# A change to a kernel

A Trainium2 kernel in Tile for eight cores. Each change is traced through the code before it is run; then its result is given, and at the end why.

## The inputs

From the reference program:

~~~python
kernel_name = 'mk_seq_postln_d2_jaxref_r8_e1020f'
~~~

The reference program's inputs, by name, type and shape, before any split over the cores:

~~~text
L0_attn_x: bfloat16 [16, 512, 128]
L0_attn_k1: bfloat16 [16, 128]
L0_attn_k2: bfloat16 [16, 128]
L0_attn_k3: bfloat16 [16, 128]
L0_attn_a1: bfloat16 [16, 64, 1]
L0_attn_a2: bfloat16 [16, 64, 1]
L0_attn_b1: bfloat16 [16, 64, 1]
L0_attn_b2: bfloat16 [16, 64, 1]
L0_attn_c: bfloat16 [16, 64, 1]
L0_attn_value_weight: bfloat16 [16, 128, 64]
L0_attn_output_weight: bfloat16 [16, 128, 64]
L0_ffn_Wr: bfloat16 [128, 8]
L0_ffn_br: bfloat16 [8]
L0_ffn_W1: bfloat16 [8, 128, 256]
L0_ffn_b1: bfloat16 [8, 256]
L0_ffn_W2: bfloat16 [8, 256, 128]
L0_ffn_b2: bfloat16 [8, 128]
L1_attn_Wqkv: bfloat16 [384, 128]
L1_attn_Wout: bfloat16 [128, 128]
L1_attn_Wpos: bfloat16 [16, 4]
L1_attn_coeffs: bfloat16 [4, 101]
L1_ffn_gate_w: bfloat16 [8, 128]
L1_ffn_shared_gate: bfloat16 [256, 128]
L1_ffn_shared_up: bfloat16 [256, 128]
L1_ffn_shared_down: bfloat16 [128, 256]
L1_ffn_r_gate: bfloat16 [8, 256, 128]
L1_ffn_r_up: bfloat16 [8, 256, 128]
L1_ffn_r_down: bfloat16 [8, 128, 256]
~~~

## The kernel

This version passes the check below. Parts that the changes do not touch are left out, as marked.

~~~python
import numpy as np
import concourse.bass as bass
from concourse import mybir
BF = mybir.dt.bfloat16
FH = mybir.dt.float16
F32 = mybir.dt.float32
ACT = mybir.ActivationFunctionType
OP = mybir.AluOpType
AX = mybir.AxisListType
class Clock:
    def __init__(self):
        self.busy, self.dep, self.done = {}, 0.0, 0.0
    def op(self, eng, cost):
        t = max(self.busy.get(eng, 0.0), self.dep) + cost
        self.busy[eng] = t
        self.done = max(self.done, t + 0.2)
        return t
class Engine:
    def __init__(self, real, name, clock):
        self.real, self.name, self.clock = real, name, clock
    def cost(self, call, aps):
        n = max(int(np.prod(a.shape[1:])) for a in aps)
# ... lines 23 to 26 left out
        if self.name == "G":
            return 0.98 if n < 16 else n * (0.0004 if call == "memset" else 0.00196) + 0.06
        if call == "bn_stats":
            return 0.2
        wide = any(a.dtype == F32 for a in aps)
        rate = 960 if wide else (1920 if call == "tensor_tensor" else 3840)
        return n / rate + 0.065
    def __getattr__(self, call):
        f = getattr(self.real, call)
        def g(*args, **kw):
            aps = [a for a in list(args) + list(kw.values()) if hasattr(a, "shape") and hasattr(a, "dtype")]
            if self.name == "T":
                aps = [kw.get("rhs", aps[0])]
            if call != "dma_start":
                self.clock.op(self.name, self.cost(call, aps))
            return f(*args, **kw)
        return g
def input_shard_spec():
    c8 = ("core_a", "core_b", "hbm")
    return {
        "L0_attn_x": (c8, None, None),
        "L0_attn_a1": (c8, None, None),
        "L0_attn_a2": (c8, None, None),
        "L0_attn_b1": (c8, None, None),
        "L0_attn_b2": (c8, None, None),
        "L0_attn_c": (c8, None, None),
    }
def _pos_matrix():
    proto = np.linspace(0.0, 1.0, 64).astype(np.float32)
    d = np.abs(np.arange(-511, 513))
    d[-1] = 511
    rel = d.astype(np.float32) / np.float32(511)
    idx = np.clip(np.round(rel * np.float32(63)).astype(np.int64), 0, 63)
    m = np.zeros((64, 1024), np.float32)
    for t in range(64):
        k = idx - t
        m[t] = np.where(k >= 0, proto[np.maximum(k, 0)], 0.0)
    return m.astype(np.float16)
def kernel(tc, ins, outs):
    nc = tc.nc
    out = outs[0]
    Q = nc.sync
    clock = Clock()
    V, S, G, T = (Engine(e, n, clock) for e, n in ((nc.vector, "V"), (nc.scalar, "S"), (nc.gpsimd, "G"), (nc.tensor, "T")))
    with (
# ... lines 72 to 75 left out
        tc.tile_pool(name="dr", bufs=1, space=bass.MemoryType.DRAM) as drp,
    ):
        def const(shape, dt, name):
            return cst.tile(shape, dt, name=name, tag=name)
        def work(shape, dt, name, bufs=2):
            return wrk.tile(shape, dt, name=name, tag=name, bufs=bufs)
        def pw(shape, dt, name):
            return ps.tile(shape, dt, name=name, tag="w", bufs=2)
        def pq(shape, dt, name):
            return ps.tile(shape, dt, name=name, tag="qk", bufs=2)
        def py(shape, dt, name):
            return ps.tile(shape, dt, name=name, tag="y", bufs=1)
        def pv(shape, dt, name):
            return ps.tile(shape, dt, name=name, tag="pv", bufs=1)
        class Stream:
            def __init__(self, name, big, y, gx=(), gh=()):
                self.n, self.big, self.y = name, big, y
                self.gx, self.gh = gx, gh
                self.p = pq if big else pw
            def w(self, shape, dt, name, bufs=1):
                return wrk.tile(shape, dt, name=name, tag=name + self.n, bufs=bufs)
        ident = const([128, 128], BF, "ident")
        iotf = wrk.tile([128, 512], F32, name="iotf", tag="th", bufs=2)
        tri = const([128, 512], BF, "tri")
        identh = const([128, 128], FH, "identh")
        ones1 = const([128, 128], BF, "ones1")
        iw = const([128, 4, 8], F32, "iw")
        pcol = const([128, 1], F32, "pcol")
        mhalf = const([128, 4], F32, "mhalf")
        cblk = const([128, 2], FH, "cblk")
        warm = const([128, 1], F32, "warm")
        b1p = const([128, 256], BF, "b1p")
        b2 = const([128, 128], BF, "b2")
# ... lines 109 to 112 left out
        def consts():
            G.memset(ident[:], 1.0)
            G.affine_select(out=ident[:], in_=ident[:], pattern=[[-1, 128]], compare_op=OP.is_equal, fill=0.0, base=0, channel_multiplier=1)
            G.iota(iotf[:], [[1, 512]], base=0, channel_multiplier=0, allow_small_or_imprecise_dtypes=True)
            G.memset(tri[:], 1.0)
            G.affine_select(out=tri[:], in_=tri[:], pattern=[[1, 512]], compare_op=OP.is_ge, fill=0.0, base=0, channel_multiplier=-1)
            G.iota(iw[:], [[0, 4], [-1, 8]], base=8, channel_multiplier=0, allow_small_or_imprecise_dtypes=True)
            G.iota(pcol[:], [[0, 1]], base=8, channel_multiplier=-1, allow_small_or_imprecise_dtypes=True)
            V.memset(warm[:], 0.0)
            S.activation(warm[:], warm[:], ACT.Sin)
            V.memset(ones1[:], 1.0)
            V.memset(mhalf[:], -0.5)
            V.memset(cblk[:], 0.0)
            V.memset(b1p[:], 0.0)
            V.memset(b2[:], 0.0)
            V.tensor_copy(identh[:], ident[:])
            V.tensor_reduce(rm[:], ident[:].rearrange("p (h d) -> p h d", h=16), AX.X, OP.add)
            V.tensor_copy(rmb[:], rm[:])
        xin = ins["L0_attn_x"]
# ... lines 132 to 135 left out
        owr = wrk.tile([128, 16, 64], BF, name="owr", tag="sl", bufs=2)
# ... lines 137 to 139 left out
        pm = wrk.tile([64, 1024], FH, name="pm", tag="th", bufs=2)
# ... lines 141 to 143 left out
        def first_loads():
            for i, n in enumerate(("a1", "b1", "a2", "b2", "c")):
                Q.dma_start(out=sraw[i : i + 1, :], in_=ins["L0_attn_" + n].rearrange("h p o -> o (h p)"))
            Q.dma_start(out=xb[0][:], in_=xin[0].rearrange("(t p) w -> p t w", p=128))
            Q.dma_start(out=vw[:], in_=ins["L0_attn_value_weight"].rearrange("h w a -> w h a"))
            for i in range(3):
                Q.dma_start(out=kraw[16 * i : 16 * i + 16, :], in_=ins[f"L0_attn_k{i + 1}"][:, :])
            Q.dma_start(out=xb[1][:], in_=xin[1].rearrange("(t p) w -> p t w", p=128))
            Q.dma_start(out=owr[:], in_=ins["L0_attn_output_weight"].rearrange("h w a -> w h a"))
        def small_loads():
            G.dma_start(out=cf[:], in_=ins["L1_attn_coeffs"][:, 0:64])
            G.dma_start(out=wpT[:], in_=ins["L1_attn_Wpos"].rearrange("h f -> f h"), allow_slow_non_contiguous=True)
            G.dma_start(out=pm[:], in_=posm[:, :])
            G.dma_start(out=wr[:], in_=ins["L0_ffn_Wr"][:, :])
            G.dma_start(out=br[:], in_=ins["L0_ffn_br"][None, :])
            G.dma_start(out=b1r, in_=ins["L0_ffn_b1"][:, :])
            G.dma_start(out=b2[0:8, :], in_=ins["L0_ffn_b2"][:, :])
# ... lines 161 to 165 left out
        graw = wrk.tile([128, 9, 2, 128], BF, name="graw", tag="ev", bufs=2)
        uraw = wrk.tile([128, 9, 2, 128], BF, name="uraw", tag="ev", bufs=2)
        draw = const([128, 9, 128, 2], BF, "draw")
        def load_w():
            Q.dma_start(out=w1[:], in_=ins["L0_ffn_W1"].rearrange("e d (p c) -> d e p c", c=2))
            Q.dma_start(out=w2[:], in_=ins["L0_ffn_W2"].rearrange("e (p c) d -> p e c d", c=2))
            Q.dma_start(out=wqr[:], in_=ins["L1_attn_Wqkv"].rearrange("(k p) d -> p k d", p=128))
            Q.dma_start(out=wor[:], in_=ins["L1_attn_Wout"][:, :])
            Q.dma_start(out=gwr[:], in_=ins["L1_ffn_gate_w"][:, :])
        def load_ffn1():
            Q.dma_start(out=graw[:, 0:8], in_=ins["L1_ffn_r_gate"].rearrange("e (p c) h -> p e c h", c=2))
            Q.dma_start(out=graw[:, 8], in_=ins["L1_ffn_shared_gate"].rearrange("(p c) h -> p c h", c=2))
            Q.dma_start(out=uraw[:, 0:8], in_=ins["L1_ffn_r_up"].rearrange("e (p c) h -> p e c h", c=2))
            Q.dma_start(out=uraw[:, 8], in_=ins["L1_ffn_shared_up"].rearrange("(p c) h -> p c h", c=2))
            Q.dma_start(out=draw[:, 0:8], in_=ins["L1_ffn_r_down"].rearrange("e h (p c) -> h e p c", c=2))
            Q.dma_start(out=draw[:, 8], in_=ins["L1_ffn_shared_down"].rearrange("h (p c) -> h p c", c=2))
        def evac(dst, src, eng):
            if eng is S:
                S.copy(dst, src)
            else:
                eng.tensor_copy(dst, src)
        def transposes(dst, srcs, ncol, eng=(V,), scale=None):
            n = len(srcs)
            for i in range(0, n, 4):
                m = min(4, n - i)
                p = pq([128, 4, ncol], BF, "tps")
                for j in range(m):
                    T.transpose(p[:, j, :], srcs[i + j], ident[0:ncol, 0:ncol])
                yield
                e = eng[(i // 4) % len(eng)]
                if scale is None:
                    evac(dst[:, i : i + m, :], p[:, 0:m, :], e)
                elif e is S:
                    S.activation(dst[:, i : i + m, :], p[:, 0:m, :], ACT.Copy, scale=scale)
                else:
                    e.tensor_scalar(dst[:, i : i + m, :], p[:, 0:m, :], scale, None, OP.mult)
        kT = const([128, 48], BF, "kT")
        owT = const([128, 8, 128], BF, "owT")
        def prep_ow():
            v = wrk.tile([128, 64, 16], BF, name="owp", tag="sl", bufs=2)
            G.tensor_copy(v[:], owr[:].rearrange("w h a -> w a h"))
            return transposes(owT, [v[:, 8 * k : 8 * k + 8, :].rearrange("p a h -> p (a h)") for k in range(8)], 128, (S,))
        eb = const([128, 16, 896], BF, "eb")
        LIMIT = 72.0
        fdr = drp.tile([16, 1024], BF, name="fdr")
        fdb = drp.tile([16, 1024], F32, name="fdb")
        bmax = const([16, 2], F32, "bmax")
        room = const([16, 1], F32, "room")
        wc = const([64, 16], FH, "wc")
        def prep_pos():
            wps = pw([64, 16], F32, "wps")
            T.matmul(wps[:], lhsT=cf[:], rhs=wpT[:], start=True, stop=True)
            V.tensor_copy(wc[:], wps[:])
            fsb = wrk.tile([16, 1024], BF, name="fsb", tag="hr", bufs=1)
            for i in range(2):
                fps = pw([16, 512], F32, "fps")
                T.matmul(fps[:], lhsT=wc[:], rhs=pm[:, 512 * i : 512 * i + 512], start=True, stop=True)
                S.activation(fsb[:, 512 * i : 512 * i + 512], fps[:], ACT.Exp)
            Q.dma_start(out=fdr[:], in_=fsb[:])
        def prep_room():
            fps = pq([16, 2, 512], F32, "fps2")
            for i in range(2):
                T.matmul(fps[:, i, :], lhsT=wc[:], rhs=pm[:, 512 * i : 512 * i + 512], start=True, stop=True)
            yield
            for i in range(2):
                raw = wrk.tile([16, 512], F32, name="fraw", tag="th", bufs=2)
                S.copy(raw[:], fps[:, i, :])
                yield
                Q.dma_start(out=fdb[:, 512 * i : 512 * i + 512], in_=raw[:])
                V.tensor_reduce(bmax[:, i : i + 1], raw[:], AX.X, OP.max, apply_absolute_value=True)
            V.tensor_tensor(room[:], bmax[:, 0:1], bmax[:, 1:2], OP.max)
            V.tensor_scalar(room[:], room[:], -1.0, LIMIT, OP.mult, OP.add)
            V.tensor_scalar(room[:], room[:], 0.0, float(8.0 ** 0.5), OP.max, OP.mult)
            V.tensor_tensor(room[:], room[:], room[:], OP.mult)
        def load_eb():
            for h in range(16):
                a = fdr[h, 0:1023]
                src = bass.AP(a.tensor, a.offset, [[1, 128], [1, 896]])
                Q.dma_start(out=eb[:, h, :], in_=src)
        wT = const([128, 4, 128], BF, "wT")
        gwT = const([128, 8], BF, "gwT")
        def prep_attn1():
            p = pq([128, 4, 128], BF, "tps")
            for j in range(3):
                T.transpose(p[:, j, :], wqr[:, j, :], ident[:])
            T.transpose(p[:, 3, :], wor[:], ident[:])
            S.copy(wT[:], p[:])
            p2 = pq([128, 8], BF, "gwp")
            T.transpose(p2[:], gwr[:], ident[0:8, 0:8])
            S.copy(gwT[:], p2[:])
            yield
        gT = const([128, 18, 128], BF, "gT")
        uT = const([128, 18, 128], BF, "uT")
        dT = const([128, 18, 128], BF, "dT")
        def prep_ffn1():
            while "l0" not in ready:
                yield
            yield from transposes(gT, [graw[:, i // 2, i % 2, :] for i in range(18)], 128, (V, S))
            yield from transposes(uT, [uraw[:, i // 2, i % 2, :] for i in range(18)], 128, (V, S))
            yield from transposes(dT, [draw[:, i // 2, :, i % 2] for i in range(18)], 128, (V, S), scale=0.5)
            yield from prep_room()
        def layernorm(c, s, o, nt, eng, mp=None, run_=False):
            st = c.w([128, 4, 6], F32, "st")
            mv = c.w([128, 4, 2], F32, "mv")
            rs = c.w([128, 4], F32, "rs")
            nm = c.w([128, 4], F32, "nm")
            ve = c.w([128, 4], F32, "ve")
            for t in range(nt):
                V.bn_stats(st[:, t, :], s[:, t, :])
                if t % 2:
                    yield
            for t in range(nt):
                V.bn_aggr(mv[:, t, :], st[:, t, :])
            if mp is None:
                V.tensor_scalar(ve[:, 0:nt], mv[:, 0:nt, 1], 1e-5, None, OP.add)
            else:
                V.tensor_tensor(ve[:, 0:nt], mv[:, 0:nt, 1], mp[1][:, 0:nt], OP.mult)
                V.tensor_scalar(ve[:, 0:nt], ve[:, 0:nt], 1e-5, None, OP.add)
            G.tensor_tensor(rs[:, 0:nt], ve[:, 0:nt], mhalf[:, 0:nt], OP.pow)
            yield
            yield
            if mp is not None:
                V.tensor_tensor(rs[:, 0:nt], rs[:, 0:nt], mp[0][:, 0:nt], OP.mult)
            if S in eng:
                V.scalar_tensor_tensor(nm[:, 0:nt], mv[:, 0:nt, 0], -1.0, rs[:, 0:nt], OP.mult, OP.mult)
            for t in range(nt):
                e = eng[t % len(eng)]
                if e is S:
                    S.activation(o[:, t, :], s[:, t, :], ACT.Identity, scale=rs[:, t : t + 1], bias=nm[:, t : t + 1])
                else:
                    e.tensor_scalar(o[:, t, :], s[:, t, :], mv[:, t, 0:1], rs[:, t : t + 1], OP.subtract, OP.mult)
                if t % 2:
                    yield
        def transpose_x(c, dst, src, idn, dt, nt=4, eng=V):
            p = c.p([128, 4, 128], dt, "xtp")
            for t in range(nt):
                T.transpose(p[:, t, :], src[:, t, :], idn[:])
            yield
            evac(dst[:, 0 : 128 * nt].rearrange("p (t n) -> p t n", t=nt), p[:, 0:nt, :], eng)
        def xt_tile(c, name, dt):
            return wrk.tile([128, 512], dt, name=name, tag="xT" + c.n, bufs=2)
        vst = [wrk.tile([128, 4, 64, 16], BF, name=f"vs{b}", tag=("xm", "vs1")[b], bufs=1) for b in range(2)]
        vs = [[vst[b][:, t] for t in range(4)] for b in range(2)]
        x0T = [const([128, 512], BF, f"x0T{b}") for b in range(2)]
        x2T = [const([128, 512], FH, f"x2T{b}") for b in range(2)]
        zs = [const([128, 4, 48], F32, f"zs{b}") for b in range(2)]
        def l0x(c, b):
            xT = x0T[b]
            run(transpose_x(c, xT, xb[b], ident, BF, eng=S if b == 0 else V))
            yield
            z = c.p([128, 4, 48], F32, "z")
            for t in range(4):
                T.matmul(z[:, t, :], lhsT=xT[:, 128 * t : 128 * t + 128], rhs=kT[:], start=True, stop=True)
            V.tensor_copy(zs[b][:, :, 0:16], z[:, :, 0:16])
            V.tensor_scalar(zs[b][:, :, 16:48], z[:, :, 16:48], 20.0, -20.0, OP.min, OP.max)
            V.tensor_tensor(zc[b][:, 1], zs[b][:, :, 16:32], zs[b][:, :, 32:48], OP.subtract)
            yield
        def l0v(c, b, engines):
            xT = x0T[b]
            for t in range(4):
                p = c.p([128, 16, 64], F32, "vp")
                for h in (0, 8):
                    T.matmul(p[:, h : h + 8, :], lhsT=xT[:, 128 * t : 128 * t + 128], rhs=vw[:, h : h + 8, :], start=True, stop=True)
                evac(vs[b][t], p[:].rearrange("p h a -> p a h"), engines[t])
                yield
        zc = [const([128, 2, 4, 16], F32, f"zc{b}") for b in range(2)]
        cr = [const([128, 2, 4, 16], BF, f"cr{b}") for b in range(2)]
        p2c = const([128, 4, 8, 2], F32, "p2c")
        def l0c(b, gv):
            z = zs[b][:, :, 0:16].rearrange("p t (r h) -> p t r h", h=2)
            for t in range(4):
                V.tensor_tensor(zc[b][:, 0, t].rearrange("p (r h) -> p r h", h=2), z[:, t], gv[:, 0, t], OP.add)
            V.tensor_scalar(zc[b][:, 0], zc[b][:, 0], 20.0, -20.0, OP.min, OP.max)
            if b == 0:
                V.tensor_scalar(p2c[:].rearrange("p t r h -> p r t h"), gv[:, 1].rearrange("p t r h -> p r t h"), 20.0, -20.0, OP.min, OP.max)
            V.tensor_tensor(zc[b][:, 1], zc[b][:, 1], p2c[:].rearrange("p t r h -> p t (r h)"), OP.subtract)
            S.activation(cr[b][:], zc[b][:], ACT.Exp)
        class L0b:
            def __init__(self, b, y):
                self.b = b
                tag, n = (("msk", 1), ("pr", 6))[b]
                if b == 0:
                    cva = wrk.tile([128, 4, 64, 16], BF, name="cv", tag=tag, bufs=n)
                    self.cvs = [cva[:, t] for t in range(4)]
                else:
                    self.cvs = [wrk.tile([128, 64, 16], BF, name=f"cv{t}", tag=tag, bufs=n)[:] for t in range(4)]
                self.yf, self.o, self.p = y, {}, {}
            def den(self):
                c = cr[self.b]
                self.dp = pw([128, 4, 16], F32, "den")
                for t in range(4):
                    for u in range(t):
                        T.matmul(self.dp[:, t, :], lhsT=ones1[:], rhs=c[:, 0, u, :], start=(u == 0), stop=False)
                    T.matmul(self.dp[:, t, :], lhsT=tri[:, 0:128], rhs=c[:, 0, t, :], start=(t == 0), stop=False)
                    T.matmul(self.dp[:, t, :], lhsT=ident[:], rhs=c[:, 1, t, :], start=False, stop=True)
            def recip(self):
                rd = work([128, 4, 16], F32, "rd")
                V.reciprocal(rd[:], self.dp[:])
                rh = work([128, 4, 16], BF, "rh")
                V.tensor_copy(rh[:], rd[:])
# ... lines 366 to 369 left out
                for u in range(4):
                    for j in range(2):
                        T.matmul(rdp[:, 128 * u : 128 * u + 128], lhsT=rdr[:, j, u].rearrange("p a h -> p (a h)"), rhs=ident[:], start=(j == 0), stop=(j == 1))
                self.rden = work([128, 512], F32, "rden")
                S.copy(self.rden[:], rdp[:])
            def cv(self, t):
                V.tensor_tensor(self.cvs[t], vs[self.b][t], cr[self.b][:, 0, t : t + 1, :].to_broadcast([128, 64, 16]), OP.mult)
            def rv(self, t, eng):
                eng.tensor_tensor(vs[self.b][t], vs[self.b][t], cr[self.b][:, 1, t : t + 1, :].to_broadcast([128, 64, 16]), OP.mult)
            def res(self):
                self.y = self.yf([128, 4, 128], F32, "y0")
                for t in range(4):
                    T.matmul(self.y[:, t, :], lhsT=x0T[self.b][:, 128 * t : 128 * t + 128], rhs=ident[:], start=(t == 0), stop=False, skip_group_check=True)
            def cum(self, k, halves=(0, 1)):
                if 0 in halves:
                    self.p[k] = pq([128, 2, 512], F32, "cum")
                p = self.p[k]
                for j in halves:
                    kk = 2 * k + j
                    for t in range(4):
                        T.matmul(p[:, j, 128 * t : 512], lhsT=self.cvs[t][:, 8 * kk : 8 * kk + 8, :], rhs=tri[:, 0 : 512 - 128 * t],
                                 start=(t == 0), stop=False, skip_group_check=True)
                    for t in range(4):
                        T.matmul(p[:, j, 128 * t : 128 * t + 128], lhsT=vs[self.b][t][:, 8 * kk : 8 * kk + 8, :], rhs=ident[:],
                                 start=False, stop=(t == 3), skip_group_check=True)
            def omul(self, k):
                self.o[k] = o = work([128, 2, 512], BF, "o0", bufs=3)
                V.tensor_tensor(o[:], self.p[k][:], self.rden[:].unsqueeze(1).to_broadcast([128, 2, 512]), OP.mult)
            def ymm(self, k):
                for j in range(2):
                    for t in range(4):
                        T.matmul(self.y[:, t, :], lhsT=self.o[k][:, j, 128 * t : 128 * t + 128], rhs=owT[:, 2 * k + j, :],
                                 start=False, stop=(2 * k + j == 7), skip_group_check=True)
        def argmax8(c, l, nt):
            mx = c.w([128, 4], F32, "mx")
            V.tensor_reduce(mx[:, 0:nt], l[:, 0:nt, :], AX.X, OP.max)
            eq = c.w([128, 4, 8], F32, "eq")
            V.tensor_tensor(eq[:, 0:nt], l[:, 0:nt], mx[:, 0:nt].unsqueeze(2).to_broadcast([128, nt, 8]), OP.is_equal)
            V.tensor_tensor(eq[:, 0:nt], eq[:, 0:nt], iw[:, 0:nt], OP.mult)
            m2 = c.w([128, 4], FH, "m2")
            V.tensor_reduce(m2[:, 0:nt], eq[:, 0:nt], AX.X, OP.max)
            return mx, m2
        def bcast_T(c, col, nt, name):
            p = c.p([128, 512], F32, name)
            for t in range(nt):
                T.matmul(p[:, 128 * t : 128 * t + 128], lhsT=col[:, t : t + 1].to_broadcast([128, 128]), rhs=identh[:], start=True, stop=True)
            return p
        def ffn0(c, b, x1, x2, ln, e1):
            xT = xt_tile(c, "x1T", FH)
            yield from transpose_x(c, xT, x1, identh, FH, eng=e1)
            yield
            l = c.p([128, 4, 8], F32, "l0")
            for t in range(4):
                T.matmul(l[:, t, :], lhsT=xT[:, 128 * t : 128 * t + 128], rhs=wr[:], start=True, stop=False)
                T.matmul(l[:, t, :], lhsT=ones1[0:1, :], rhs=br[:], start=False, stop=True)
            yield
            mx, m2 = argmax8(c, l, 4)
# ... lines 427 to 435 left out
            V.tensor_reduce(dn[:], d[:], AX.X, OP.add)
            mp = c.w([128, 4], F32, "mp")
            V.reciprocal(mp[:], dn[:])
            mq = c.w([128, 4], F32, "mq")
            V.tensor_tensor(mq[:], mp[:], mp[:], OP.mult)
            yield
            while b and ("ffn0", b - 1) not in ready:
                yield
            dg = work([128, 4, 128], FH, "dg", bufs=1)
            m = wrk.tile([128, 8, 512], FH, name="msk", tag="msk", bufs=1)
            xm = wrk.tile([128, 8, 512], FH, name="xm", tag="xm", bufs=1)
# ... lines 447 to 449 left out
            def hp(e):
                for i in range(2):
                    T.matmul(pc[i][:], lhsT=w1[:, e, :, i], rhs=xm[:, e, :], start=(e == 0), stop=False)
            for e in c.gx:
                V.tensor_scalar(m[:, e, :], idx[:], float(8 - e), None, OP.is_equal)
                G.tensor_tensor(xm[:, e, :], xT[:], m[:, e, :], OP.mult)
            order = [e for e in range(8) if e not in c.gx]
            for n, e in enumerate(order):
                V.tensor_scalar(m[:, e, :], idx[:], float(8 - e), None, OP.is_equal)
# ... lines 459 to 468 left out
            for i in range(2):
                T.matmul(pc[i][:], lhsT=b1p[:].rearrange("k (p c) -> k p c", c=2)[:, :, i], rhs=ohT[:], start=False, stop=True)
            yield
            y = c.y([128, 4, 128], F32, "y1")
            for t in range(4):
                T.matmul(y[:, t, :], lhsT=ohT[:, 128 * t : 128 * t + 128], rhs=b2[:], start=(t == 0), stop=False, skip_group_check=True)
                T.matmul(y[:, t, :], lhsT=dg[:, t, :], rhs=x1[:, t, :], start=False, stop=False, skip_group_check=True)
            for i in range(2):
                if i == 0 and e1 is S:
                    S.activation(h[:, i, :], pc[i][:], ACT.Relu)
                else:
                    V.tensor_scalar(h[:, i, :], pc[i][:], 0.0, None, OP.max)
            yield 0
            yield from select_out(c, y, h, m, lambda e, i: w2[:, e, i, :], 4)
            ready.add(("ffn0", b))
            yield 0
            for _ in layernorm(c, y, x2, 4, ln, (mp, mq)):
                yield 0
            yield
        def select_out(c, y, h, m, w, nt, inter=False):
            n = 128 * nt
            order = [e for e in range(8) if e not in c.gh] + list(c.gh)
            hms = {}
            def hm_(e):
                hms[e] = work([128, 2, 512], BF, "hmg" if e in c.gh else "hm", bufs=2)
                (G if e in c.gh else V).tensor_tensor(hms[e][:, :, 0:n], h[:, :, 0:n], m[:, e : e + 1, 0:n].to_broadcast([128, 2, n]), OP.mult)
            def ym_(e, last):
                for i in range(2):
                    for t in range(nt):
                        T.matmul(y[:, t, :], lhsT=hms[e][:, i, t:n:nt] if inter else hms[e][:, i, 128 * t : 128 * t + 128], rhs=w(e, i),
                                 start=False, stop=(last and i == 1), skip_group_check=True)
            for e in c.gh:
                hm_(e)
            for k, e in enumerate(order):
                if e not in c.gh:
                    hm_(e)
                if k:
                    ym_(order[k - 1], False)
                yield 0
            ym_(order[-1], True)
        def qkv(c, b, x2, res, e1):
            xT = x2T[b]
            yield from transpose_x(c, xT, x2, identh, FH, eng=e1)
            yield
            xR = xt_tile(c, "x2R", FH)
# ... lines 514 to 537 left out
        def load_qz(qh, qT, h0=0):
            for h in range(h0, 16):
                Q.dma_start(out=qz[qh][8 * h : 8 * h + 8, h, :], in_=qT[8 * h : 8 * h + 8, 256 * qh : 256 * qh + 256])
        SC = float(8.0 ** -0.5)
        safe = [const([1, 1], mybir.dt.int32, f"safe{b}") for b in range(2)]
        def bound(b):
            sq = [wrk.tile([128, 512], BF, name="sq", tag="o0", bufs=3) for _ in range(2)]
# ... lines 545 to 556 left out
            for i in range(2):
                T.transpose(p[:, i, :], n1[:, i, :], ident[:])
            yield
            n2 = work([16, 2], F32, "n2")
# ... lines 561 to 571 left out
        def exact(b):
            ok = nc.values_load(safe[b][:], engines=GUARD, min_val=0, max_val=1)
            p_ = pw if b == 0 else pq
            qT, kT_, va_ = r[b][0:3]
            with tc.If(ok == 0):
                with tc.For_i(0, 16) as h:
                    bt = wrk.tile([128, 896], F32, name="bt", tag="vs1", bufs=1)
                    nc.scalar.dma_start(out=bt[:], in_=bass.AP(fdb.tensor, fdb[0, 0:1].offset + h * 1024, [[1, 128], [1, 896]]))
                    km = wrk.tile([128, 512], BF, name="km", tag="dg", bufs=1)
                    nc.vector.tensor_scalar(km[:].rearrange("p (t n) -> p t n", t=4), kT_[:].rearrange("p (t n) -> p t n", t=4)[:, ::-1, :],
                                            rm[:, bass.ds(h, 1)], None, OP.mult)
                    for it in range(4):
                        p = p_([128, 512], F32, "xs")
                        nc.tensor.matmul(p[:], lhsT=qT[:, 128 * it : 128 * it + 128], rhs=km[:], start=True, stop=True)
                        l = wrk.tile([128, 512], F32, name="xl", tag="o0", bufs=3)
# ... lines 587 to 590 left out
                        e = wrk.tile([128, 512], BF, name="xe", tag="o0", bufs=3)
                        nc.scalar.activation(e[:], l[:], ACT.Exp, bias=m[:, 1:2])
                        q = p_([128, 4, 128], BF, "xt")
                        for j in range(4):
                            nc.tensor.transpose(q[:, j, :], e[:, 128 * j : 128 * j + 128], ident[:])
                        eT = wrk.tile([128, 4, 128], BF, name="xeT", tag="o0", bufs=3)
                        nc.vector.tensor_copy(eT[:], q[:])
# ... lines 598 to 600 left out
                        d = work([128, 1], F32, "xd")
                        nc.vector.reciprocal(d[:], a[:, 8:9])
                        nc.vector.tensor_scalar(o1[b][:, it, bass.ds(h * 8, 8)], a[:, 0:8], d[:], None, OP.mult)
        GUARD = (mybir.EngineType.PE, mybir.EngineType.Activation, mybir.EngineType.DVE, mybir.EngineType.SP, mybir.EngineType.Pool)
# ... lines 605 to 608 left out
        def u_scores(n):
            b, qh, h0, jt = units[n]
            sc[n] = pq([128, 4, 256], F32, "sc")
            for i in (0, 2):
                T.matmul(sc[n][:, i : i + 2, :], lhsT=r[b][1][:, 128 * jt : 128 * jt + 128],
                         rhs=qz[qh][:, h0 + i : h0 + i + 2, :], start=True, stop=True)
        def u_exp(n):
            pr[n] = work([128, 4, 256], BF, "pr", bufs=6)
            S.activation(pr[n][:], sc.pop(n)[:], ACT.Exp, scale=SC)
        def on_pool(n):
            return n % 8 in (1, 4, 6)
        def u_bias(n):
            b, qh, h0, jt = units[n]
            off = 384 - 128 * jt + 256 * qh
            (G if on_pool(n) else V).tensor_tensor(pr[n][:], pr[n][:], eb[:, h0 : h0 + 4, off : off + 256], OP.mult)
        def u_values(n):
            b, qh, h0, jt = units[n]
# ... lines 626 to 632 left out
            if n % 16 == 15:
                rc = work([128, 2, 16], F32, "rc")
                V.reciprocal(rc[:], a[:, :, :, 8])
                V.tensor_tensor(o1[b][:, 2 * qh : 2 * qh + 2, :].rearrange("p t (h d) -> p t h d", h=16), a[:, :, :, 0:8],
                                rc[:].unsqueeze(3).to_broadcast([128, 2, 16, 8]), OP.mult)
# ... lines 638 to 640 left out
        class Attn:
            def __init__(self, before):
                self.before, self.s, self.e, self.m, self.v = before, {}, {}, {}, -1
            def scores(self, n):
                clock.dep = self.e.get(n - 2, 0.0)
                u_scores(n)
                self.s[n] = clock.busy["T"] + 0.2
            def exps(self):
                self.scores(0)
                for n in range(len(units)):
                    while self.v < n - 6:
                        self.vals.step()
                    self.before(n)
                    if n + 1 < len(units):
                        self.scores(n + 1)
                    clock.dep = self.s[n]
                    u_exp(n)
                    self.e[n] = clock.busy["S"] + 0.2
                    yield self.e[n] - 0.9
            def biases(self):
                for n in range(len(units)):
                    while n not in self.e:
                        yield
                    yield self.e[n]
                    u_bias(n)
                    self.m[n] = clock.busy["G" if on_pool(n) else "V"] + 0.2
            def values(self):
                for n in range(len(units)):
                    while n not in self.m:
                        if n in self.e:
                            self.bias.step()
                        yield
                    yield self.m[n]
                    u_values(n)
                    self.v = n
            def chains(self, now):
                self.exp, self.bias, self.vals = (Chain(g, now) for g in (self.exps(), self.biases(), self.values()))
                return [self.exp, self.bias, self.vals]
        class Chain:
            def __init__(self, gen, ready=0.0, late=0.0):
                self.gen, self.ready, self.late, self.live = gen, ready, late, True
            def step(self):
                clock.dep = clock.done = self.ready
                try:
                    at = next(self.gen)
                    self.ready = at or max(clock.done, self.ready + 0.3)
                except StopIteration:
                    self.live = False
        def merge(chains, until=None, before=None):
            while any(c.live for c in (chains if until is None else [until])):
                c = min((c for c in chains if c.live), key=lambda c: c.ready + c.late)
                if before:
                    before(c)
                c.step()
        def proj(c, b, o1, x3, t0, nt, eng, e1):
            oT = xt_tile(c, "oT", BF)
            yield from transpose_x(c, oT, o1[:, t0 : t0 + nt], ident, BF, nt, e1)
            yield
            p = c.y([128, 4, 128], F32, "yp")
            for t in range(nt):
                T.matmul(p[:, t, :], lhsT=oT[:, 128 * t : 128 * t + 128], rhs=wT[:, 3, :], start=True, stop=False)
                T.matmul(p[:, t, :], lhsT=x2T[b][:, 128 * (t0 + t) : 128 * (t0 + t) + 128], rhs=identh[:], start=False, stop=True)
            yield
            yield from layernorm(c, p, x3[:, t0 : t0 + nt], nt, eng)
            yield
        silu = []
        def ffn1_tiles(b):
            return tuple(
                wrk.tile([128, k, 512], dt, name=n, tag=t, bufs=m)
                for k, dt, n, t, m in ((8, FH, "msk", "vs1" if b else "msk", 1), (8, FH, "xm", "xmT" if b else "xm", 1),
                                       (2, BF, "h0", "o0" if b else "h0", 3 if b else 1), (2, BF, "hr", "o0" if b else "hr", 3 if b else 1))
            )
        def ffn1(c, b, x3, fin, t0, nt, eng, e1, tiles):
            n = 128 * nt
            x3v = x3[:, t0 : t0 + nt]
            xT = xt_tile(c, "x3T", FH)
            yield from transpose_x(c, xT, x3v, identh, FH, nt, e1)
            yield
            l = c.p([128, 4, 8], F32, "l1")
# ... lines 720 to 728 left out
            for t in range(nt):
                T.matmul(y[:, t, :], lhsT=xT[:, t:n:nt], rhs=identh[:], start=(t == 0), stop=False, skip_group_check=True)
            yield
            ip = bcast_T(c, m2, nt, "idp")
# ... lines 733 to 740 left out
            class Glu:
                def __init__(self, ci, h):
                    self.ci, self.h = ci, h
                    self.g = c.p([128, 512], F32, "gp")
                    self.u = c.p([128, 512], F32, "up")
                def mm(self, e, xx, first, last):
                    T.matmul(self.g[:, 0:n], lhsT=gT[:, 2 * e + self.ci, :], rhs=xx, start=first, stop=last)
                    T.matmul(self.u[:, 0:n], lhsT=uT[:, 2 * e + self.ci, :], rhs=xx, start=first, stop=last)
                def act(self):
                    self.done = bool(silu)
                    self.th = work([128, 512], F32, "th")
                    if self.done:
                        S.activation(self.th[:, 0:n], self.g[:, 0:n], ACT.Silu)
                    else:
                        S.activation(self.th[:, 0:n], self.g[:, 0:n], ACT.Tanh, scale=0.5)
                def mul(self):
                    if self.done:
                        V.scalar_tensor_tensor(self.h[:, self.ci, 0:n], self.th[:, 0:n], 2.0, self.u[:, 0:n], OP.mult, OP.mult)
                        return
                    sl = work([128, 512], F32, "sl")
                    V.scalar_tensor_tensor(sl[:, 0:n], self.th[:, 0:n], 1.0, self.g[:, 0:n], OP.add, OP.mult)
                    V.tensor_tensor(self.h[:, self.ci, 0:n], sl[:, 0:n], self.u[:, 0:n], OP.mult)
            def mask(es, eng):
                for e in es:
                    V.tensor_scalar(m[:, e, 0:n], idx[:, 0:n], float(8 - e), None, OP.is_equal)
                for e in es:
                    eng.tensor_tensor(xm[:, e, 0:n], xsT[:, 0:n], m[:, e, 0:n], OP.mult)
            vm = iter([e for e in range(8) if e not in c.gx])
            def masks(k):
                mask([e for e in (next(vm, None) for _ in range(k)) if e is not None], V)
            g = Glu(0, hs)
            g.mm(8, xT[:, 0:n], True, True)
            mask(c.gx, G)
            yield
            g.act()
            masks(2)
            yield
            g.mul()
            yield
            g = Glu(1, hs)
            g.mm(8, xT[:, 0:n], True, True)
            masks(2)
            yield
            g.act()
            masks(2)
            yield
            g.mul()
            yield
            order = [e for e in range(8) if e not in c.gx] + list(c.gx)
            def hmask(e, ci):
                (G if e in c.gh else V).tensor_tensor(hm[ci][:, e, :], hr[:, ci], m[:, e], OP.mult)
            def ymm(e, ci, last=False):
                for t in range(nt):
                    T.matmul(y[:, t, :], lhsT=hm[ci][:, e, t:n:nt], rhs=dT[:, 2 * e + ci, :], start=False, stop=last, skip_group_check=True)
            for ci in range(2):
                g = Glu(ci, hr)
                for k, e in enumerate(order):
                    g.mm(e, xm[:, e, 0:n], k == 0, k == 7)
                    if ci == 0 and k % 2 == 0:
                        masks(2)
                    if ci == 0 and k in (2, 4):
                        for t in range(nt):
                            T.matmul(y[:, t, :], lhsT=hs[:, k // 4, t:n:nt], rhs=dT[:, 16 + k // 4, :],
                                     start=False, stop=False, skip_group_check=True)
                    if k % 2:
                        yield
                g.act()
                if b and ci:
                    for e in ho:
                        ymm(e, 0)
                yield
                g.mul()
                if b and not ci:
                    hm = [wrk.tile([128, 8, 512], BF, name="hm0", tag="xm", bufs=1)]
                    ho = [e for e in range(8) if e not in c.gh] + list(c.gh)
                    for e in list(c.gh) + ho[:-len(c.gh)]:
                        hmask(e, 0)
                yield
            spare.append(c)
            if b:
                hm.append(wrk.tile([128, 8, 512], BF, name="hm1", tag="msk", bufs=1))
                hmask(6, 1)
                for k, e in enumerate([e for e in range(8) if e != 6]):
                    V.tensor_tensor(hm[1][:, e, :], hr[:, 1], m[:, e], OP.mult)
                    ymm(e, 1)
                    yield 0
                ymm(6, 1, True)
                yield
                yield from layernorm(c, y, fin, nt, [S])
                yield
                return
            yield from select_out(c, y, hr, m, lambda e, i: dT[:, 2 * e + i, :], nt, True)
            yield
            yield from layernorm(c, y, fin, nt, [S] if silu else eng)
            yield
        spare = []
        pending = []
        def send(b, fin, t0, nt):
            ev_ = work([128, 8, 256], BF, "ev", bufs=2)
            with tc.collective(replica_groups=[list(range(8))], shared_outs=[ev_[:]], sems=1) as cc:
                (recv,) = cc.sems
                cc.remote_dma_broadcast_einops(ev_[:], fin[:, 0:nt].rearrange("p t w -> p (t w)"), remote_sem=recv, repeat="R p f -> S p R f")
                cc.wait_inc(recv, 16, acquire=[ev_[:]])
            o = out.rearrange("(r b) (p t) w -> b p r (t w)", b=2, p=128)[b]
            pending.append((o[:, :, 128 * t0 : 128 * (t0 + nt)], ev_[:]))
        def flush(engines):
            for i, (o, e) in enumerate(pending):
                engines[i % len(engines)].dma_start(out=o, in_=e)
            pending.clear()
        def drive(main, side, k, drain=True):
            for m in main:
                for _ in range(k if m is None else m):
                    next(side, None)
            if drain:
                for _ in side:
                    pass
        def run(g):
            for _ in g:
                pass
        def chain(*gs):
            for g in gs:
                yield from g
        x1 = [const([128, 4, 128], FH, f"x1_{b}") for b in range(2)]
        x2 = [const([128, 4, 128], FH, f"x2_{b}") for b in range(2)]
        x3 = [const([128, 4, 128], FH, f"x3_{b}") for b in range(2)]
        o1 = [const([128, 4, 128], BF, f"o1_{b}") for b in range(2)]
        fin = [const([128, 4, 128], BF, f"fin{i}") for i in range(4)]
        A = Stream("a", True, pv, (4,), (6,))
        B = Stream("b", False, pv)
        C = Stream("b", False, py)
        E = Stream("a", True, pv, (4,), (6, 2))
        F = Stream("a", False, py, (1, 4, 6), (2, 6))
        def tail(c, b, f, t0, nt, eng, e1, tiles):
            while any((b, (t0 + t) // 2) not in ready for t in range(nt)):
                yield
            yield from proj(c, b, o1[b], x3[b], t0, nt, eng, e1)
            yield from ffn1(c, b, x3[b], fin[f], t0, nt, eng, e1, tiles)
            for t in range(0, nt, 2):
                send(b, fin[f][:, t : t + 2], t0 + t, 2)
        MAGIC = 12582912.0
        TWOPI = 2 * np.pi
        if True:
            first_loads()
            consts()
            abp = pw([128, 5], BF, "abp")
            T.transpose(abp[:], sraw[:], ident[0:5, 0:5])
            abf = const([128, 5], F32, "abf")
            V.tensor_scalar(abf[:, 0:4:2], abp[:, 0:4:2], float(1.0 / (511.0 * TWOPI)), None, OP.mult)
            V.tensor_scalar(abf[:, 1:4:2], abp[:, 1:4:2], float(1.0 / TWOPI), None, OP.mult)
            small_loads()
            lx = l0x(B, 0)
            sinv = []
            for f in range(2):
                sarg = wrk.tile([128, 512], F32, name="sarg", tag="pr", bufs=6)
                skk = wrk.tile([128, 512], F32, name="skk", tag="pr", bufs=6)
                sv = wrk.tile([128, 512], FH, name="sinv", tag="o0", bufs=3)
# ... lines 897 to 901 left out
                if f == 0:
                    next(lx)
                    V.tensor_copy(cblk[0:64, 0:1], abp[0:64, 4:5])
                    V.tensor_copy(cblk[64:128, 1:2], abp[64:128, 4:5])
            S.activation(warm[:], warm[:], ACT.Exp)
            run(transposes(kT[:].rearrange("p (o k) -> p o k", o=1), [kraw[:]], 48))
            lx1 = l0x(B, 1)
# ... lines 909 to 960 left out
            load_w()
            load_ffn1()
            load_eb()
            b0.omul(0)
            b0.ymm(0)
            b1.cv(2)
            b1.rv(2, G)
            b0.cum(2)
            b0.omul(1)
            b1.cv(3)
            b1.rv(3, G)
            b0.ymm(1)
            b1.recip()
            b0.cum(3)
            b0.omul(2)
            b0.ymm(2)
            b1.res()
            b1.cum(0)
            b0.omul(3)
            b0.ymm(3)
            ln0 = layernorm(F, b0.y, x1[0], 4, [S])
        def l0_rest():
            for k in range(1, 4):
                b1.cum(k, (0,))
                yield
                b1.cum(k, (1,))
                yield
                b1.omul(k - 1)
                yield
                b1.ymm(k - 1)
                yield
            b1.omul(3)
            yield
            b1.ymm(3)
            yield
            ready.add("l0")
            yield from layernorm(B, b1.y, x1[1], 4, [S])
            yield
        def zero_qz1():
            for h in (0, 8):
                G.memset(qz[1][:, h : h + 8], 0.0)
            yield
        run(prep_attn1())
        now = max(clock.busy.values())
        first = Chain(chain(ln0, zero_qz1(), ffn0(F, 0, x1[0], x2[0], [S], S), qkv(A, 0, x2[0], r[0], V)), now)
        side = Chain(chain(l0_rest(), ffn0(C, 1, x1[1], x2[1], [V], V), qkv(C, 1, x2[1], r[1], V), bound(1), tail(C, 0, 0, 0, 4, [V], V, 0)), now, 0.4)
        prep = Chain(prep_ffn1(), now, 1.0)
        merge([first, side, prep], first)
        merge([prep])
        last, state = [], [0]
        def before(n):
            if n + 1 == 32:
                while len(r[1]) < 5:
                    side.step()
            if n >= 16 and r[1] and not state[0]:
                load_qz(0, r[1][0])
                state[0] = 1
            if n + 1 == 32:
                load_qz(1, r[1][0])
        now = max(clock.busy.values())
        main = Attn(before).chains(now)
        main.append(Chain(bound(0), now, 2.0))
        side.late = -0.6
        merge(main + [side], main[2])
        silu.append(True)
        j0 = pq([128, 512], F32, "junk0")
        for _ in range(6):
            T.matmul(j0[:], lhsT=ident[:], rhs=tri[:], start=True, stop=True)
        side.late = 0.5
        S.activation(warm[:], warm[:], ACT.Silu)
        end = Chain(tail(E, 1, 1, 0, 4, [S], S, 1), main[2].ready)
        junk = []
        def keep_warm(c):
            if not spare:
                return
            if not junk:
                junk.append(pw([128, 512], F32, "junk"))
            k = min(2, int((c.ready - clock.busy["T"]) / 0.6))
            for _ in range(k):
                clock.dep = 0.0
                T.matmul(junk[0][:], lhsT=ident[:], rhs=tri[:], start=True, stop=True)
        merge([side, end], side, keep_warm)
        flush([Q])
        merge([end], None, keep_warm)
        flush([Q, S])
~~~

## The check

Each version is built for the chip and then run in the instruction-level simulator with its race detector on. The run must end, and the outputs must be finite and agree with the reference within bounds. A version can fail by a data race, a semaphore race, a deadlock, NaN or inf, wrong values, a read of memory that it has not written, or a refusal by the build. The simulator fills memory that was never written with NaN and refuses most reads of bytes that still belong to an earlier tile. Tile gives a tile its slot at its first write; tiles of one tag take their slots in the order in which the code first writes them, while other ready work may be reordered; a deadlock over slots is found when the kernel is built. The race detector takes semaphore waits and drains, with what follows from them, as order. Queue order serves between TensorE's matmuls and transposes, except in the row-tile case below; on another engine it does not order a compute instruction's write after an earlier compute instruction's read, whatever the distance. It also counts as data races, when nothing orders them, two engines on one PSUM bank and 32-partition quadrant, reads included; two matmuls from different row tiles of one tiling mode into one bank and quadrant; and two Pool instructions in which different Q7 cores both read or both write the same 16 partitions, the cores being counted from each operand's start partition. A wait on an engine's compute instruction covers its earlier compute instructions. Most reads of SBUF or PSUM bytes last written under another tensor's name are refused, padding included.

## Change 1, to the kernel above

~~~diff
--- before.py
+++ after.py
@@ -264,7 +264,7 @@
             yield from transposes(uT, [uraw[:, i // 2, i % 2, :] for i in range(18)], 128, (V, S))
             yield from transposes(dT, [draw[:, i // 2, :, i % 2] for i in range(18)], 128, (V, S), scale=0.5)
             yield from prep_room()
-        def layernorm(c, s, o, nt, eng, mp=None, run_=False):
+        def layernorm(c, s, o, nt, eng, mp=None, root=False):
             st = c.w([128, 4, 6], F32, "st")
             mv = c.w([128, 4, 2], F32, "mv")
             rs = c.w([128, 4], F32, "rs")
@@ -281,7 +281,11 @@
             else:
                 V.tensor_tensor(ve[:, 0:nt], mv[:, 0:nt, 1], mp[1][:, 0:nt], OP.mult)
                 V.tensor_scalar(ve[:, 0:nt], ve[:, 0:nt], 1e-5, None, OP.add)
-            G.tensor_tensor(rs[:, 0:nt], ve[:, 0:nt], mhalf[:, 0:nt], OP.pow)
+            if root:
+                S.activation(rs[:, 0:nt], ve[:, 0:nt], ACT.Sqrt)
+                V.reciprocal(rs[:, 0:nt], rs[:, 0:nt])
+            else:
+                G.tensor_tensor(rs[:, 0:nt], ve[:, 0:nt], mhalf[:, 0:nt], OP.pow)
             yield
             yield
             if mp is not None:
@@ -806,11 +810,14 @@
                         yield
                 g.act()
                 if b and ci:
+                    S.activation(warm[:], warm[:], ACT.Sqrt)
                     for e in ho:
                         ymm(e, 0)
                 yield
                 g.mul()
                 if b and not ci:
+                    while not spare:
+                        yield
                     hm = [wrk.tile([128, 8, 512], BF, name="hm0", tag="xm", bufs=1)]
                     ho = [e for e in range(8) if e not in c.gh] + list(c.gh)
                     for e in list(c.gh) + ho[:-len(c.gh)]:
@@ -818,6 +825,8 @@
                 yield
             spare.append(c)
             if b:
+                while side.live:
+                    yield
                 hm.append(wrk.tile([128, 8, 512], BF, name="hm1", tag="msk", bufs=1))
                 hmask(6, 1)
                 for k, e in enumerate([e for e in range(8) if e != 6]):
@@ -826,8 +835,7 @@
                     yield 0
                 ymm(6, 1, True)
                 yield
-                yield from layernorm(c, y, fin, nt, [S])
-                yield
+                yield from layernorm(c, y, fin, nt, [V, S, V, V], root=True)
                 return
             yield from select_out(c, y, hr, m, lambda e, i: dT[:, 2 * e + i, :], nt, True)
             yield
@@ -1023,10 +1031,7 @@
         side.late = -0.6
         merge(main + [side], main[2])
         silu.append(True)
-        j0 = pq([128, 512], F32, "junk0")
-        for _ in range(6):
-            T.matmul(j0[:], lhsT=ident[:], rhs=tri[:], start=True, stop=True)
-        side.late = 0.5
+        side.late = 1.5
         S.activation(warm[:], warm[:], ACT.Silu)
         end = Chain(tail(E, 1, 1, 0, 4, [S], S, 1), main[2].ready)
         junk = []
~~~

### Trace

1. The diff, hunk by hunk.
 - `layernorm` signature: `run_=False` becomes `root=False`.
 - `layernorm` body: with `root`, a ScalarE Sqrt from `ve` to `rs` and an in-place VectorE reciprocal of `rs` replace the Pool `pow`. Buffers are SBUF F32 [128,4], tags `rs`+stream and `ve`+stream.
 - `ffn1`, `b and ci`: a Sqrt on `warm` before the `ymm(e, 0)` block.
 - `ffn1`, `b and not ci`: `while not spare: yield` before `hm0` (tag "xm", 1 slot).
 - `ffn1`, `b`: `while side.live: yield` before `hm1` (tag "msk", 1 slot).
 - Last layernorm of `b == 1`: engines `[V, S, V, V]` with `root=True`; its trailing `yield` goes.
 - Driver: `j0` (PSUM tag "qk") and six matmuls removed; `side.late` 0.5 becomes 1.5.

2. Renamed parameter. Does any caller pass `run_`? The printed calls are in `proj`, `ffn1`, `ffn0`, `ln0` and `l0_rest`, and none names it. The left-out lines of `ffn0` and `ffn1` are not shown and cannot be judged. The printed callers all fit the new signature.

3. Operands of the root path. `ve[:, 0:4]` is written by `V.tensor_scalar(ve..., 1e-5, None, OP.add)` because `mp is None`. ScalarE then reads it and writes `rs`; VectorE reads and rewrites `rs`. All are F32 in SBUF, which both engines may use. These are tiles of one pool, so the dependencies ve→Sqrt, Sqrt→reciprocal and reciprocal→`nm` are tracked and given waits, including the same-engine one. Input to Sqrt is variance + 1e-5, which is positive, so no NaN arises and the reciprocal is finite.

4. Is the result the same value? 1/sqrt(ve) equals ve to the power -0.5. The Trainium skill gives measured Sqrt errors of tens of ULP in fp32 (page "ScalarE: Activation LUTs"), far below the bf16 rounding of `fin`. The same skill page advises Sqrt and a VectorE reciprocal rather than the Rsqrt function. Values agree.

5. The mixed engine list. For nt = 4, `eng[t % 4]` gives t=0 V, t=1 S, t=2 V, t=3 V. `if S in eng` holds, so `nm[:, 0:4]` is written before the S form uses `nm[:, 1:2]` as bias. The V form takes `mv[:, t, 0:1]` and `rs[:, t:t+1]`, two F32 pointer scalars, with one PSUM tensor input, and writes bf16 to SBUF `fin[1][:, t, :]`. Every one of the four rows is written once, so `send` reads `[0:2]` and `[2:4]` fully written.

6. Question: do V and S reading one bank at once collide? `y` is [128,4,128] F32 = 2048 bytes per partition, one bank of tag "pv". V reads columns 0..127 while S may read 128..255 in the same bank and quadrants; reads count as a conflict. `y` is one tile, however, and same-bank accesses from two engines within one tensor are serialized by the bank tracker, reads included. The sequence becomes V(t0), S(t1), V(t2), V(t3), with waits between the engine changes. Closed as cost in time only.

7. `warm` and Sqrt. Its printed history is memset 0, Sin → 0, Exp → 1, Silu → about 0.73, then Sqrt → about 0.85. It is one [128,1] tile written in place by ScalarE under tracking. An activation on it in left-out lines is not visible; on the printed ones the argument of Sqrt is positive. Table loads are placed ahead of each activation that needs one by the compiler, so intervening Identity calls by the side chain do not run on a wrong table.

8. `while not spare: yield`. Can it spin for ever? For `b == 1` the step is reached in `merge([side, end], side, keep_warm)`. Each bare yield raises `end.ready` to at least `ready + 0.3`; the choice is the minimum of `ready + late`, with side's late at 1.5. After some trips end exceeds side and side steps. Side reaches `spare.append(c)` after its own two Glu rounds, and its own path has `b == 0`, so it meets neither loop. If side had already finished, `spare` is filled and the loop takes zero trips. It ends.

9. What the wait does for slots. `hm0` takes tag "xm", whose previous owner is `ffn1_tiles(0)`'s `xm`. Side's last reads of it are the `g.mm(e, xm...)` calls at ci = 1, k = 7, emitted before `spare.append(c)`. Hence `hm0`'s first write now always follows every reader of the old tile in code order, and the slot release precedes it. The emission is stricter than before.

10. `while side.live: yield`. `side` is a local of `kernel` assigned before `end` is stepped, so the closure cell is filled. Side turns not live on StopIteration inside the merge; its steps are guaranteed as in step 8. At that moment the merge with `until=side` returns, `flush([Q])` runs, and `merge([end], None, ...)` resumes end with the loop false. `hm1` (tag "msk") thus follows all of side's `select_out` reads of `m`. No cycle.

11. "ev" slots. There are two buffers. Side's two sends fill them; end's sends now cannot be written before side ends and `flush([Q])` has emitted the stores that read them. The third `ev_` can then wait on a release that exists in earlier code. Closed by the position of `flush([Q])`.

12. `keep_warm` during the spins. `if not spare: return` keeps `junk` from being made until side's `spare.append(c)`, because end now cannot append first. `junk` takes one of the two "w" slots; side afterwards runs `select_out`, `layernorm` and `send`, none of which calls `c.p`. E uses `pq`. No printed user is left to starve. In each spin at most two junk matmuls are added; they write their own bank and TensorE queue order covers repeated writes.

13. Removal of `j0` and the new lateness. `j0` was written and never read, so no consumer or wait for data is lost; one occupant of "qk" leaves. The lateness lets end run ahead of side up to the `spare` wait. Shared tags on that stretch: "th" (2 slots), where each chain holds one tile from `act` to the following `mul`; "o0", used by end for `hs` and `hr` and not by side's b = 0 tail; stream tags differ ("a" and "b"). PSUM differs too: end uses qk and pv, side w and y. Any interleaving leaves each chain able to release. Lines 720–728 and 733–740 are left out and not judged.

14. Accumulation in `y` of E. `start` is at t == 0 of the residual matmuls, and `ymm(6, 1, True)` still comes last, after all `ymm(e, 0)` and the other `ymm(e, 1)`. The order is unchanged by the waits. E = 6 has its `hm[1]` written by `hmask(6, 1)` before it.

15. The trailing `yield` removed after the last layernorm only affects emission pacing; `send` then reads `fin[1]` through tracked dependencies.

16. Weighing. No printed line yields a fault. The riskiest new access is the VectorE and ScalarE reading of the one bank of `y` in the last layernorm, closed by same-bank serialization within a tile; next is the generator waits, closed by `ready + 0.3` and the StopIteration path. The forecast is a pass, with residual doubt in the interleaving of left-out lines.

Verdict before the run: it passes the check (chance of passing: 86 in 100).

### Result

The version passed the check.

## Why change 1 passed

A near version deadlocked:

~~~text
concourse.bass_interp.DeadlockException: Deadlock detected!
Tile hm1_2964 (needed by I-2965, InstTensorTensor from kernel.py::42) is waiting for a slot of tag 'msk' of pool 'wrk' (bufs=1); all of that tag's slots are held by msk_2290.
If the tiles on a line above must be live at the same time, raise bufs= for their tag or give some of them another tag.
Core 0, ins I-2967, InstMatmult from kernel.py::42 deadlocked waiting for instruction I-2966, InstTensorTensor from kernel.py::42 to complete in instruction I-2967
Core 0, ins I-2968, InstMatmult from kernel.py::42 deadlocked waiting for instruction I-2966, InstTensorTensor from kernel.py::42 to complete in instruction I-2968
[cut]
~~~

From that version to this one:

~~~diff
--- before.py
+++ after.py
@@ -817,4 +817,6 @@
                 g.mul()
                 if b and not ci:
+                    while not spare:
+                        yield
                     hm = [wrk.tile([128, 8, 512], BF, name="hm0", tag="xm", bufs=1)]
                     ho = [e for e in range(8) if e not in c.gh] + list(c.gh)
@@ -824,4 +826,6 @@
             spare.append(c)
             if b:
+                while side.live:
+                    yield
                 hm.append(wrk.tile([128, 8, 512], BF, name="hm1", tag="msk", bufs=1))
                 hmask(6, 1)
@@ -1028,5 +1032,5 @@
         merge(main + [side], main[2])
         silu.append(True)
-        side.late = 3.0
+        side.late = 1.5
         S.activation(warm[:], warm[:], ACT.Silu)
         end = Chain(tail(E, 1, 1, 0, 4, [S], S, 1), main[2].ready)
~~~

Every version puts `hm1` in tag "msk" with `bufs=1`. The previous tile of that tag is the side chain's `msk`, made by `ffn1_tiles(0)` and read last by its `select_out`, through `hm_`.

The message names the wait: `hm1_2964` waits for a slot of 'msk' that `msk_2290` holds. By the Tile model, that slot is freed only after every accessor of the old tile. If the end chain emits the `hm1` writes before the side chain has emitted its `select_out`, those reads come later in code.

Side's stream C has `gh=()`, so they are VectorE products. They likely queue behind the VectorE write I-2966, likely the first product after `hmask(6, 1)`. The matmuls I-2967 and I-2968 are shown waiting for I-2966.

The near version had `side.late = 3.0` and nothing before `hm.append(...)`, so the end chain could get that far ahead. Here `while side.live: yield` holds the write back until the side generator has finished emitting, so all reads of `msk` precede it in code. `merge` keeps picking the side chain, because each empty yield adds 0.3 to the end chain's `ready`.

The original kernel had no such guard; only clock pacing with `side.late = 0.5` kept the order. Whether 1.5 without the guard would pass: not run.

On a chip. No chip run of this version is shown, and a pass in the simulator leaves that open.

The trace in hindsight. The forecast was right. Step 10 decided it: the `side.live` loop puts the first write of `hm1` after all of side's `select_out` reads of `m`, which is the order whose absence accounts for the slot wait in the near version's message. Step 8 supplies the other half, that the spin ends. The run settles, for this checker, the V/S alternation on `y` in steps 5 and 6, the "ev" slots of step 11 and the slot interleaving of steps 12 and 13. Steps 2, 7 and 13 leaned partly on left-out lines and said so. Step 16 ranked the bank sharing as riskiest, ahead of the generator waits, though the near version failed on slot order.

To carry over. When a change alters the pacing of merged generators that reuse a one-slot tag, check that the new tile's first write is emitted after the other generator's last read of the old tile by a real condition on that generator, not by a lateness constant; then check that the wait lets the other generator advance.
